# A change to a kernel

A Trainium2 kernel in raw Bass. Each change is traced through the code before it is run; then its result is given, and at the end why.

## The inputs

The reference program's inputs, by name, type and shape:

~~~text
x: float32 [4, 512, 256]
ctx_1024: float32 [4, 64, 256]
condB_tau: float32 [4]
fside_BxS2_0: float32 [4, 64]
condB_pt: float32 [4]
_lenS2: int32 [4]
L0_xcond_Wq: float32 [256, 256]
L0_xcond_bq: float32 [256]
L0_xcond_Wk: float32 [256, 256]
L0_xcond_bk: float32 [256]
L0_xcond_Wv: float32 [256, 256]
L0_xcond_bv: float32 [256]
L0_xcond_Wo: float32 [256, 256]
L0_xcond_bo: float32 [256]
L0_ffn_gate_w: float32 [256, 8]
L0_ffn_w1: float32 [8, 256, 1024]
L0_ffn_w2: float32 [8, 1024, 256]
L1_xcond_Wq: float32 [256, 256]
L1_xcond_bq: float32 [256]
L1_xcond_Wk: float32 [256, 256]
L1_xcond_bk: float32 [256]
L1_xcond_Wv: float32 [256, 256]
L1_xcond_bv: float32 [256]
L1_xcond_Wo: float32 [256, 256]
L1_xcond_bo: float32 [256]
L1_ffn_router_w: float32 [256, 8]
L1_ffn_router_b: float32 [8]
L1_ffn_routed_w1: float32 [8, 256, 128]
L1_ffn_routed_w3: float32 [8, 256, 128]
L1_ffn_routed_w2: float32 [8, 128, 256]
L1_ffn_shared_w1: float32 [2, 256, 128]
L1_ffn_shared_w3: float32 [2, 256, 128]
L1_ffn_shared_w2: float32 [2, 128, 256]
L2_xcond_W_a: float32 [256, 256]
L2_xcond_W_c: float32 [256, 512]
L2_ffn_gate_w: float32 [8, 256]
L2_ffn_gate_b: float32 [8]
L2_ffn_W1: float32 [8, 256, 1024]
L2_ffn_b1: float32 [8, 1024]
L2_ffn_W2: float32 [8, 1024, 256]
L2_ffn_b2: float32 [8, 256]
L3_xcond_Wq: float32 [256, 256]
L3_xcond_bq: float32 [256]
L3_xcond_Wk: float32 [256, 256]
L3_xcond_bk: float32 [256]
L3_xcond_Wv: float32 [256, 256]
L3_xcond_bv: float32 [256]
L3_xcond_Wo: float32 [256, 256]
L3_xcond_bo: float32 [256]
L3_ffn_router_gate: float32 [256, 8]
L3_ffn_gate_w: float32 [8, 256, 1024]
L3_ffn_up_w: float32 [8, 256, 1024]
L3_ffn_down_w: float32 [8, 1024, 256]
~~~

## The kernel

This version passes the check below. Parts that the changes do not touch are left out, as marked.

~~~python
import math
from contextlib import ExitStack
import numpy as np
import concourse.bass as bass
from concourse import mybir
FP32 = mybir.dt.float32
FP32R = mybir.dt.float32r
BF16 = mybir.dt.bfloat16
I32 = mybir.dt.int32
ALU = mybir.AluOpType
ACT = mybir.ActivationFunctionType
AX = mybir.AxisListType
P = 128
B, SEQ, D = 4, 512, 256
T = B * SEQ
TILES = T // P
TPB = SEQ // P
DC = D // P
HEADS, DK = 16, 16
HPC = HEADS // DC
PAIRS = HEADS // 2
KEYS = 64
VW = 2 * DK + 2
E = 8
F = 1024
FC = F // P
FPAIRS = FC // 2
HID = 128
SHARED = 2
E_ALL = E + SHARED
SLOTS = 256
# ... lines 32 to 37 stand in the diff
WINDOW, DEV_POW = 16.0, 128.0
BANK = 512
LOWEST = -3.0e38
ARENA = 15360
class Signal:
    def __init__(self, semaphore, base):
        self.sem, self.base = semaphore, base
    def __call__(self, n):
        return self.sem, self.base + n
class Chain:
    def __init__(self, eng, sig, base=0):
        self.eng, self.sig, self.base, self.n = eng, sig, base, 0
    def add(self, ins):
        self.n += 1
        ins.then_inc(self.sig.sem, 1)
    def wait(self):
        self.eng.wait_ge(*self.sig(self.base + self.n))
    def link(self, ins):
        self.add(ins)
        self.wait()
# ... lines 58 to 60 left out
class Stage:
    def __init__(self, sync, gpsimd, scalar, vector, tensor):
        self.sync, self.gpsimd, self.scalar, self.vector, self.tensor = sync, gpsimd, scalar, vector, tensor
def build(nc, io, out, stages=8):
    with ExitStack() as ctx:
        def sb(name, shape, dt=FP32):
            return ctx.enter_context(nc.sbuf_tensor(name, shape, dt))
        sems, begins = {}, {}
        def signal(name, total, first=1):
            if name not in sems:
                sems[name] = [ctx.enter_context(nc.semaphore(name)), first]
                begins[name] = first
            entry = sems[name]
            entry[1] += total
            return Signal(entry[0], entry[1] - total)
# ... lines 76 to 78 left out
        before = sb("before", [P, P], BF16)
        ones_bf = sb("ones_bf", [P, P], BF16)
        head_of = sb("head_of", [P, HPC])
        rank_of = sb("rank_of", [P, E])
        key_no = sb("key_no", [P, KEYS])
        tile_no = sb("tile_no", [P, NT])
        step_no = sb("step_no", [P, KMAX])
        neg_half = sb("neg_half", [P, TPB])
# ... lines 87 to 93 stand in the diff
        var_eps = sb("var_eps", [P, TPB])
        rstd = sb("rstd", [P, TPB])
        scrap = sb("scrap", [P, 1])
        with ExitStack() as shared:
            def at_sb(name, shape, dt=FP32):
                return shared.enter_context(nc.sbuf_tensor(name, shape, dt))
            def both(name, *shape):
                names = "abcd"[:len(shape)]
                t = at_sb(name, [P, 2, int(np.prod(shape))], FP32R)
                if len(shape) == 1:
                    return [t[:, z, :] for z in range(2)]
                return [t[:, z, :].rearrange(f"p ({' '.join(names)}) -> p {' '.join(names)}",
                                             **dict(zip(names[1:], shape[1:]))) for z in range(2)]
            kbd = both("kbd", DC, B, HPC * KEYS)
            vbd = both("vbd", PAIRS * P)
            wp = [both(f"w{k}", DC, D) for k in "kvqo"]
            ctxp = both("ctx_parts", DC, B, 2, KEYS)
# ... lines 111 to 114 left out
            rows = at_sb("rows", [33, 4 * D], FP32R)
            ones33 = at_sb("ones33", [33, 2 * P], FP32R)
            rows_raw = at_sb("rows_raw", [33, 3 * D])
            w_raw_t = at_sb("w_raw", [P, 4, DC, D])
            w_raw = [w_raw_t[:, n] for n in range(4)]
            zero_one = at_sb("zero_one", [P, 2, 256])
            kt_t, kt_low_t = at_sb("kt", [P, DC, B * KEYS]), at_sb("kt_low", [P, DC, B * KEYS])
            kt_high_t = at_sb("kt_high", [P, DC, B * KEYS], FP32R)
            kt, kt_low, kt_high = kt_t[:, :, :], kt_low_t[:, :, :], kt_high_t[:, :, :]
            probs_t, top_t = at_sb("probs", [P, 2, HEADS * KEYS]), at_sb("top", [P, 2, HEADS])
            probs, top = ([z[:, n, :] for n in range(2)] for z in (probs_t, top_t))
            xnb_t = at_sb("xnb", [P, 2, 2, D])
            xnb = [xnb_t[:, n] for n in range(2)]
            total_t, inverse_t = at_sb("sums", [P, 2, HEADS]), at_sb("inverse", [P, 2, HEADS])
# ... lines 129 to 134 stand in the diff
            v = arena[0:parts, at:at + n]
            if len(shape) == 1:
                return v
            names = "abcd"[:len(shape)]
            return v.rearrange(f"p ({' '.join(names)}) -> p {' '.join(names)}",
                               **dict(zip(names[1:], shape[1:])))
        w_parts = sb("w_parts", [P, 20480], FP32R)
        h_parts = sb("h_parts", [P, 8192], FP32R)
        xT_parts = sb("xT_parts", [P, 2048], FP32R)
# ... lines 144 to 173 stand in the diff
                    g.sem_inc(semaphore, begins[name])
            g.memset(delta_q[:, :, :], 0.0).then_inc(s_memset.sem, 1)
            g.memset(ident[:, :], 0.0).then_inc(s_memset.sem, 1)
            g.memset(before[:, :], 1.0).then_inc(s_memset.sem, 1)
            g.memset(head_of[:, :], 1.0).then_inc(s_memset.sem, 1)
            g.memset(ones_row[:, :], 1.0).then_inc(s_memset.sem, 1)
# ... lines 180 to 187 stand in the diff
                            base=0, pattern=[[1, P]], channel_multiplier=-1).then_inc(s_const.sem, 1)
            g.affine_select(out=head_of[:, :], in_=head_of[:, :], compare_op=ALU.is_ge, fill=0.0,
                            base=0, pattern=[[-DK, HPC]], channel_multiplier=1).then_inc(s_const.sem, 1)
# ... lines 191 to 197 stand in the diff
        def vector(v):
            v.wait_ge(*s_in(IN_DMAS * 16))
# ... lines 200 to 218 stand in the diff
            ch.wait()
            v.memset(scrap[:, :], 0.0)
            for j in range(TPB):
                ch.add(v.bn_aggr(moments[:, j, :], stats[:, j, :]))
            ch.wait()
            v.tensor_scalar(var_eps[:, :], moments[:, :, 1], EPS, None, ALU.add).then_inc(s_var.sem, 1)
            v.wait_ge(*s_rstd(i + 1))
            for j in range(TPB):
                v.tensor_scalar(dst[:, j, :], tile_of(i, j), moments[:, j, 0:1], rstd[:, j:j + 1],
                                ALU.subtract, ALU.mult).then_inc(s_norm.sem, 1)
        def tile_of(i, j):
            return x[:, bass.ds(i * TPB + j, 1), :].rearrange("p a d -> p (a d)")
# ... lines 231 to 234 left out
        UNITS = T // UNIT
        PASSES = ((0, 0), (0, 1), (1, 0))
        def attention(L, x_before, x_here=None, mixture=None):
            gather, add, s_comb = mixture or (None, None, None)
            LINKS = 4 + 2
            io_w = {k: io[f"L{L}_xcond_W{k}"] for k in "kvqo"}
# ... lines 241 to 251 left out
            s_var, s_rstd, s_norm = signal("attn_variance", UNITS), signal("attn_rstd", UNITS), signal("attn_normed", TILES)
            s_xT_ps, s_xhi, s_xT = (signal(f"attn_xT_{k}", UNITS) for k in ("in_psum", "high", "split"))
# ... lines 254 to 275 left out
            def first(i):
# ... lines 277 to 281 left out
            def sync(sp):
# ... lines 283 to 289 left out
                for at in (0, 32):
                    for n, k in enumerate("qvo"):
                        sp.dma_start(rows_raw[at:at + 1, n * D:(n + 1) * D],
                                     io[f"L{L}_xcond_b{k}"].rearrange("(o d) -> o d", o=1)).then_inc(s_w.sem, 16)
# ... lines 294 to 337 left out
            def tensor(t_eng):
# ... lines 339 to 384 left out
                def step(i, k):
# ... lines 386 to 421 left out
                    if has(s + 3):
                        u = s + 3
                        t.wait_ge(*s_norm(2 * u + 2))
# ... lines 425 to 429 left out
                        ins.then_inc(s_xT_ps.sem, 1)
# ... lines 431 to 445 left out
            def scalar(a):
# ... lines 447 to 451 left out
                for z in range(2):
                    a.copy(vbd[z].rearrange("p (g n) -> p g n", g=4),
                           zero_one[:, 0, :].unsqueeze(1).to_broadcast([P, 4, 256])).then_inc(s_clear.sem, 1)
                a.wait_ge(*s_w(11 * 16))
                a.copy(rows[:, 0:D], delta_q[:, :, :].rearrange("p b k -> p (b k)")).then_inc(s_rows.sem, 1)
                a.copy(rows[:, D:4 * D], rows_raw[:, :]).then_inc(s_high.sem, 1)
# ... lines 458 to 463 left out
                def spread_values(b):
                    for z in range(2):
                        of = vp[z][:, bass.ds(b, 1), :].rearrange("p a (c j two k) -> p (a c) j two k", c=DC, j=4, two=2)
                        to = vbd[z].rearrange("p (c j m) -> p c j m", c=DC, m=P)
                        for j in range(4):
                            for half in range(2):
                                keys, at = slice(64 * half, 64 * half + 64), (2 * j + half) * DK
                                a.copy(to[keys, :, j, at:at + DK], of[keys, :, j, half, :]).then_inc(s_vbd.sem, 1)
# ... lines 472 to 482 left out
                def step(i, k):
# ... lines 484 to 508 left out
                    if has(s + 3):
                        u = s + 3
                        a.wait_ge(*s_xT_ps(u + 1))
# ... lines 512 to 516 left out
            def vector(v):
# ... lines 518 to 524 left out
                low(rows[32:33, D:4 * D], rows_raw[32:33, :], rows[32:33, D:4 * D]).then_inc(s_low.sem, 1)
# ... lines 526 to 531 left out
                for oc in range(DC):
                    v.scalar_tensor_tensor(kt[:, oc, :].rearrange("p (b k) -> p b k", b=B),
                                           bank(0)[:, oc * 256:(oc + 1) * 256].rearrange("p (b k) -> p b k", b=B),
                                           small[:, oc:oc + 1], tau_q[:, :].unsqueeze(2).to_broadcast([P, B, KEYS]),
                                           ALU.add, ALU.mult).then_inc(s_kt.sem, 1)
# ... lines 537 to 550 left out
                def invert(u, n):
                    v.wait_ge(*s_exp(2 * u + n + 1))
                    v.reduce_sum(total[n], probs[n].rearrange("p (h k) -> p h k", k=KEYS), AX.X).then_inc(s_sum.sem, 1)
# ... lines 554 to 562 left out
                def step(i, k):
# ... lines 564 to 578 left out
                    if has(s + 3):
                        u = s + 3
                        ch.wait()
                        v.wait_ge(*s_norm(2 * u))
# ... lines 583 to 585 left out
                        ch.wait()
# ... lines 587 to 596 left out
                    if has(s + 3):
                        u = s + 3
                        v.wait_ge(*s_rstd(u + 1))
                        v.wait_ge(*s_xT_ps(none_if_first(u - 1)))
                        for n in range(2):
                            v.tensor_scalar(xnb[k % 2][:, n, :], x_tile(2 * u + n), moments[:, n, 0:1], rstd[:, n:n + 1],
                                            ALU.subtract, ALU.mult).then_inc(s_norm.sem, 1)
# ... lines 604 to 631 left out
            return Stage(sync, gpsimd, scalar, vector, tensor), [s_x(TILES)]
        raw = [view(k * 2048, 2048) for k in range(3)]
        x_rows = view(6144, 2, SB, D)
        y_rows = view(7168, 2, SB, D)
        h_raw = view(8192, 2, 2 * SLOTS)
        h_gate = view(9216, 2, 2 * SLOTS)
        work = [view(7168 + k * TILES * E, TILES, E) for k in range(16)]
# ... lines 639 to 641 left out
        xn = view(11264, TILES, D)
# ... lines 643 to 647 left out
        slot_f = sb("slot_f", [P, 2, TILES])
        slot = sb("slot", [P, 2, TILES], I32)
        expert_f = sb("expert_f", [1, NT])
        expert = sb("expert", [1, NT], I32)
        counts = sb("counts", [P, 8, E])
        limit = sb("limit", [P, E], I32)
        tries = sb("tries", [P, 3, E], I32)
# ... lines 655 to 661 stand in the diff
            s_var, s_rstd, s_norm = signal("variance", B), signal("rstd", B), signal("route_normed", TILES)
            s_xT_ps, s_xT = signal("route_xT_in_psum", B), signal("route_xT", 2 * B)
            s_lg_ps, s_lg = signal("route_logits_in_psum", B), signal("route_logits", 1)
            s_less, s_exp = signal("route_shifted", 1), signal("route_exp", 1)
# ... lines 666 to 676 stand in the diff
                for i in range(B):
                    g.wait_ge(*s_var(i + 1))
                    g.tensor_tensor(rstd16[:, of_batch(i)], var_eps16[:, of_batch(i)], neg_half[:, :], ALU.pow)\
                        .then_inc(s_rstd.sem, 1)
            def tensor(t):
                t.wait_ge(*s_w(16 * (2 if bias is not None else 1)))
                wait_all(t, x_before)
                def logits(i):
                    t.wait_ge(*s_xT(2 * i + 2))
                    for j in range(TPB):
                        o = bank(4)[:, (TPB * i + j) * E:(TPB * i + j + 1) * E]
                        for c in range(DC):
                            ins = t.matmul(o, route_xT[:, i % 2, c, j * P:(j + 1) * P], router_w[:, c, :], start=(c == 0),
                                           stop=(c == DC - 1 and bias is None))
                        if bias is not None:
                            ins = t.matmul(o, ones_row[:, :], router_b[:, :], start=False, stop=True)
                    ins.then_inc(s_lg_ps.sem, 1)
                for i in range(B):
                    if i >= 2:
                        t.wait_ge(*s_xT(2 * i - 2))
                    for j in range(TPB):
                        t.wait_ge(*s_norm(TPB * i + j + 1))
                        for c in range(DC):
                            ins = t.transpose(bank(2 * (i % 2) + c)[:, j * P:(j + 1) * P],
                                              xn[:, TPB * i + j, c * P:(c + 1) * P], ident[:, :])
                    ins.then_inc(s_xT_ps.sem, 1)
                    if i >= 1:
                        logits(i - 1)
                logits(B - 1)
                if L == 1:
                    return
                t.wait_ge(*s_mask(1))
# ... lines 709 to 714 stand in the diff
                             start=True, stop=True).then_inc(s_count.sem, 1)
                if SEARCH:
                    t.wait_ge(*s_mask(SEARCH + 2))
                    t.matmul(bank(3)[:, 0:256], before[:, :], masks_bf[:, :, :, :], start=True, stop=True)
                    t.matmul(bank(4)[:, 0:256], ones_bf[:, :], masks_bf[:, :, :, :],
                             start=True, stop=True).then_inc(s_count.sem, 1)
            def scalar(a):
                for i in range(B):
                    a.wait_ge(*s_xT_ps(i + 1))
# ... lines 724 to 728 left out
                if L == 1:
                    a.activation(tile_rows[0][:, :], tile_rows[0][:, :], ACT.Exp).then_inc(s_exp.sem, 1)
                else:
                    a.activation(work[0], work[0], ACT.Exp).then_inc(s_exp.sem, 1)
            def per_tile(row):
                return row.unsqueeze(2).to_broadcast([P, TILES, E])
            def vector(v):
                ch = Chain(v, s_ch)
                def moments_of(i):
                    for n in range(TPB * i, TPB * i + TPB):
                        ch.add(v.bn_stats(stats16[:, n, :], x[:, n, :]))
                    ch.wait()
                    for n in range(TPB * i, TPB * i + TPB):
                        ch.add(v.bn_aggr(moments16[:, n, :], stats16[:, n, :]))
                    ch.wait()
                    v.tensor_scalar(var_eps16[:, of_batch(i)], moments16[:, of_batch(i), 1], EPS, None, ALU.add).then_inc(s_var.sem, 1)
                moments_of(0)
                for i in range(B):
# ... lines 747 to 749 left out
                    for n in range(TPB * i, TPB * i + TPB):
                        v.tensor_scalar(xn[:, n, :], x[:, n, :], moments16[:, n, 0:1], rstd16[:, n:n + 1],
                                        ALU.subtract, ALU.mult).then_inc(s_norm.sem, 1)
# ... lines 753 to 757 left out
                if L != 1:
                    ch.link(v.reduce_max(top_row, values, AX.X))
                    v.tensor_tensor(values, values, per_tile(top_row), ALU.subtract).then_inc(s_less.sem, 1)
# ... lines 761 to 780 left out
                if L == 1:
                    v.tensor_tensor(top_row, best[:, 1, :], best[:, 0, :], ALU.subtract).then_inc(s_less.sem, 1)
# ... lines 783 to 791 left out
                if L == 1:
                    ch.link(v.memset(gates[:, :, :], 1.0))
                    v.tensor_tensor(gates[:, :, 0:E], work[4], work[5], ALU.add).then_inc(s_slot.sem, 1)
                    v.wait_ge(*s_slot(1))
                    return
                def over_tiles():
# ... lines 798 to 805 left out
                    ch.link(v.tensor_tensor(b, a, bank(4)[:, 0:256].rearrange("p (c t e) -> p c t e", c=2, e=E), ALU.subtract))
# ... lines 807 to 812 left out
                number, tiles, end, other, first = (counts[:, k, :] for k in range(5))
                ch.link(v.tensor_tensor(number, total[:, 0, TILES - 1, :], total[:, 1, TILES - 1, :], ALU.add))
                more = work[0].rearrange("p t e -> p (t e)")[:, 0:E * KMAX].rearrange("p (e k) -> p e k", k=KMAX)
                ch.link(v.tensor_tensor(more, number.unsqueeze(2).to_broadcast([P, E, KMAX]),
                                        step_no[:, :].unsqueeze(1).to_broadcast([P, E, KMAX]), ALU.is_gt))
# ... lines 818 to 824 left out
                end = a
                ch.link(v.tensor_tensor(first, end, tiles, ALU.subtract))
                ch.link(v.tensor_scalar(first, first, float(SLOTS), None, ALU.mult))
                ch.link(v.tensor_tensor(work[1], place[:, 0, :, :], place[:, 1, :, :], ALU.add))
                ch.link(v.tensor_tensor(work[2], work[1], first.unsqueeze(1).to_broadcast([P, TILES, E]), ALU.add))
# ... lines 830 to 840 stand in the diff
                    ch.link(v.tensor_tensor(kept, masks[:, :, :, :], place, ALU.mult))
                    ch.link(v.reduce_sum(slot_f[:, :, :], kept, AX.X))
                    ch.link(v.scalar_tensor_tensor(best[:, :, :], slot_f[:, :, :], CAP - 0.5, best[:, :, :], ALU.is_lt, ALU.mult))
                if L == 3:
                    gate, over, at_limit = work[4], work[6], work[7]
                    ch.link(v.memset(limit[:, :], 0))
                    passed = view(7168 + 8 * TILES * E, 3, TILES, E)
                    for n in range(SEARCH):
# ... lines 849 to 851 left out
                        ch.wait()
                        ch.link(v.tensor_tensor(passed, gate.unsqueeze(1).to_broadcast([P, 3, TILES, E]),
                                                tries[:, :, :].bitcast(FP32).unsqueeze(2).to_broadcast([P, 3, TILES, E]),
# ... lines 855 to 859 left out
                        ch.link(v.tensor_scalar(counts[:, 0:3, :], bank(5)[:, 0:3 * E].rearrange("p (k e) -> p k e", e=E),
                                                CAP3 - 0.5, float(1 << shift), ALU.is_gt, ALU.mult))
                        with nc.allow_low_precision("one of four multiples of a power of two"):
                            ch.link(v.reduce_sum(tries[:, 0, :], counts[:, 0:3, :].rearrange("p k e -> p e k"), AX.X))
                        ch.link(v.tensor_tensor(limit[:, :], limit[:, :], tries[:, 0, :], ALU.bitwise_or))
                    limit_f = limit[:, :].bitcast(FP32).unsqueeze(1).to_broadcast([P, TILES, E])
                    ch.add(v.tensor_tensor(over, gate, limit_f, ALU.is_gt))
                    ch.link(v.tensor_tensor(at_limit, gate, limit_f, ALU.is_equal))
# ... lines 868 to 872 left out
                    ch.link(v.tensor_scalar(room, total[:, 0, TILES - 1, :], -1.0, float(CAP3), ALU.mult, ALU.add))
                    ch.link(v.tensor_tensor(work[3], place[:, 1, :, :], room.unsqueeze(1).to_broadcast([P, TILES, E]), ALU.is_lt))
                    ch.link(v.tensor_tensor(work[5], work[3], at_limit, ALU.mult))
                    ch.link(v.tensor_tensor(work[3], work[5], over, ALU.add))
                    kept = view(7168 + 12 * TILES * E, 2, TILES, E)
                    ch.link(v.tensor_tensor(kept, masks[:, :, :, :], work[3].unsqueeze(1).to_broadcast([P, 2, TILES, E]), ALU.mult))
                    ch.link(v.reduce_sum(slot_f[:, :, :], kept, AX.X))
                    ch.link(v.tensor_tensor(best[:, :, :], best[:, :, :], slot_f[:, :, :], ALU.mult))
            return Stage(sync, gpsimd, scalar, vector, tensor), [s_slot(1)]
        def moe(L, kind, w1, w2, w3=None, b1=None, b2=None, routed=None):
            lead = 0 if w3 is not None else 1
            w_ins = [w1] + ([w3] if w3 is not None else [])
# ... lines 885 to 891 left out
                         for u in range(lead + 1)]
            h_part = [[h_parts[:, (2 * u + q) * 2048:(2 * u + q + 1) * 2048].rearrange("p (c s) -> p c s", c=FC)
                       for q in range(2)] for u in range(2)]
            x_part = [[xT_parts[:, (2 * u + q) * 512:(2 * u + q + 1) * 512].rearrange("p (c s) -> p c s", c=DC)
                       for q in range(2)] for u in range(2)]
# ... lines 897 to 907 stand in the diff
            s_split = [signal(f"moe_w_split{m}", 2 * NT, first=2) for m in range(n_in)]
            s_split2 = signal("moe_w2_split", 2 * NT, first=2)
            s_xT_ps = [signal(f"moe_xT_in_psum{u}", half[u]) for u in range(2)]
            s_xhi, s_xsplit = signal("moe_x_high", NT), signal("moe_x_split", NT)
            s_hps = signal("moe_h_in_psum", FPAIRS * NT)
            s_act = signal("moe_activated", FPAIRS * NT)
            s_gated = signal("moe_gated", FPAIRS * NT if kind == "swiglu" else 0)
            s_hhi, s_hsplit = signal("moe_h_high", FPAIRS * NT), signal("moe_h_split", FPAIRS * NT)
            s_mm2 = [signal(f"moe_mm2{u}", half[u]) for u in range(2)]
            s_y = [signal(f"moe_y_in_sbuf{u}", half[u]) for u in range(2)]
            s_stored = [signal(f"moe_y_stored{u}", 16 * half[u], first=0) for u in range(2)]
            s_yfree = [signal(f"moe_y_buffer_free{u}", half[u]) for u in range(2)]
            def none_if_first(n):
                return max(n, 0) if isinstance(n, int) else n
            def exists(t):
                return not isinstance(t, int) or 0 <= t < NT
            def tiles(eng, step):
                pairs = (NT - 2) // 2
# ... lines 926 to 930 left out
                for t in range(2 * pairs, NT):
                    step(t, t % 2, t // 2)
            def sync(sp):
                wait_all(sp, routed)
                def expert_of(t):
                    return sp.value_load(expert[0:1, bass.ds(t, 1)] if not isinstance(t, int) else expert[0:1, t:t + 1],
                                         min_val=0, max_val=E - 1)
                def load_in(t, e, h):
                    for m in range(n_in):
                        sp.wait_ge(*s_split[m](none_if_first(2 * t - 1 + h)))
                        sp.dma_start(raw[m][:, h * F:(h + 1) * F],
                                     w_ins[m][bass.ds(e, 1), h * P:(h + 1) * P, :].rearrange("a p f -> p (a f)"))\
                            .then_inc(s_raw[m][h].sem, 16)
                def load_out(t, e, h):
                    sp.wait_ge(*s_split2(none_if_first(2 * t - 1 + h)))
# ... lines 946 to 960 stand in the diff
                        sp.wait_ge(*s_mm2[u](it))
                        sp.dma_start(b2_buf[:, u, :], b2[bass.ds(e, 1), :]).then_inc(s_b2[u].sem, 16)
                for t in range(3):
                    if t > 0 and t - 1 < 1 + lead:
                        e = expert_of(t - 1)
                        for h in range(2):
                            load_out(t - 1, e, h)
# ... lines 968 to 976 stand in the diff
                        e_out = expert_of(t + 1 + lead)
                    if exists(t + 3):
                        e_in = expert_of(t + 3)
                    for h in range(2):
                        if exists(t + 1 + lead):
                            load_out(t + 1 + lead, e_out, h)
                        if exists(t + 3):
                            load_in(t + 3, e_in, h)
# ... lines 985 to 1000 stand in the diff
                    g.wait_ge(*s_stored[u](16 * (it + 1)))
                    g.sem_inc(s_yfree[u].sem, 1)
                tiles(g, step)
            def tensor(t_eng):
                def product(o, pairs, first, last):
                    (ah, al), (bh, bl) = pairs
                    t_eng.matmul(o, ah, bh, start=first, stop=False)
# ... lines 1008 to 1014 stand in the diff
                            o = bank(6)[:, c * SLOTS + s * P:c * SLOTS + (s + 1) * P]
                            ins = t_eng.transpose(o, x_rows[:, u, s, c * P:(c + 1) * P], ident[:, :])
                    ins.then_inc(s_xT_ps[u].sem, 1)
                def hidden(t, u, it):
                    for m in range(n_in):
                        t_eng.wait_ge(*s_split[m](2 * t + 2))
                    t_eng.wait_ge(*s_xsplit(t + 1))
                    for p in range(FPAIRS):
                        for m in range(n_in):
                            k = p if n_in == 1 else 2 * m + p % 2
                            if n_in == 1 and (not isinstance(t, int) or t > 0):
                                t_eng.wait_ge(*s_act(FPAIRS * (t - 1) + p + 1))
                            if n_in == 2 and (not isinstance(t, int) or t > 0 or p >= 2):
                                t_eng.wait_ge(*(s_act, s_gated)[m](FPAIRS * t + p - 1))
                            for q in range(2):
                                f = 2 * p + q
                                for c in range(DC):
                                    ins = product(bank(k)[:, q * SLOTS:(q + 1) * SLOTS],
# ... lines 1033 to 1035 left out
                def output(t, u, it):
                    t_eng.wait_ge(*s_split2(2 * t + 2))
                    t_eng.wait_ge(*s_y[u](it))
                    if b2 is not None:
                        t_eng.wait_ge(*s_b2[u](16 * (it + 1)))
                    for s in range(SB):
                        o = bank(4 + u)[:, s * D:(s + 1) * D]
                        for f in range(FC):
                            if s == 0 and f % 2 == 0:
                                t_eng.wait_ge(*s_hsplit(FPAIRS * t + f // 2 + 1))
# ... lines 1046 to 1061 left out
            def scalar(a):
# ... lines 1063 to 1080 left out
                def high_x(t, u, it):
                    a.wait_ge(*s_xT_ps[u](it + 1))
                    a.copy(x_part[u][0], bank(6).rearrange("p (c s) -> p c s", c=DC)).then_inc(s_xhi.sem, 1)
                def activate(t, u, it, p):
                    a.wait_ge(*s_hps(FPAIRS * t + p + 1))
                    first = isinstance(t, int) and t == 0 and p < 2
# ... lines 1087 to 1101 left out
                def evict(t, u, it):
                    a.wait_ge(*s_mm2[u](it + 1))
                    a.wait_ge(*s_yfree[u](it))
                    a.copy(y_rows[:, u, :, :], bank(4 + u).rearrange("p (s d) -> p s d", s=SB)).then_inc(s_y[u].sem, 1)
# ... lines 1106 to 1133 left out
            def vector(v):
# ... lines 1135 to 1148 left out
                def low_x(t, u, it):
                    v.wait_ge(*s_xhi(t + 1))
                    v.tensor_tensor(x_part[u][1], bank(6).rearrange("p (c s) -> p c s", c=DC),
                                    x_part[u][0].bitcast(FP32), ALU.subtract).then_inc(s_xsplit.sem, 1)
# ... lines 1153 to 1164 left out
                def low_h(t, u, it, p):
                    hi, lo = (h_part[u][z][:, 2 * p:2 * p + 2, :].rearrange("p c s -> p (c s)") for z in range(2))
                    v.wait_ge(*s_hhi(FPAIRS * t + p + 1))
                    v.tensor_tensor(lo, h_raw[:, p % 2, :], hi.bitcast(FP32), ALU.subtract).then_inc(s_hsplit.sem, 1)
# ... lines 1169 to 1203 left out
        def combine():
            s_back = [signal(f"moe_gathered{k}", 16 * GATHERS * (UNITS // RING), first=0) for k in range(RING)]
            s_comb = signal("moe_combined", GATHERS * UNITS)
            def gather(g, u):
                if u >= RING:
                    g.wait_ge(*s_comb(GATHERS * (u - RING + 1)))
                for n in range(GATHERS):
                    tile, c = 2 * u + n // 2, n % 2
                    g.indirect_dma_start(out=y_back[:, GATHERS * (u % RING) + n, :], out_offset=None, in_=ys,
                                         in_offset=bass.IndirectOffsetOnAxis(ap=slot[:, c, tile:tile + 1], axis=0))\
                        .then_inc(s_back[u % RING].sem, 16)
            def add(v, u):
                v.wait_ge(*s_back[u % RING](16 * GATHERS * (u // RING + 1)))
                for c in range(2):
                    if c == 1:
                        v.wait_ge(*s_comb(GATHERS * u + 2))
                    for t in range(2):
                        v.scalar_tensor_tensor(x[:, 2 * u + t, :], y_back[:, GATHERS * (u % RING) + 2 * t + c, :],
                                               best[:, c, 2 * u + t:2 * u + t + 1], x[:, 2 * u + t, :],
                                               ALU.mult, ALU.add).then_inc(s_comb.sem, 1)
            return gather, add, s_comb
        def combine_and_store(before):
            gather, add, s_comb = combine()
# ... lines 1227 to 1241 left out
        def dense_experts(routed_w, shared_w, routed, x_before):
# ... lines 1243 to 1254 left out
            s_blk, s_xT_ps, s_xhi, s_xlo = (signal("dense_block", B), signal("dense_xT_in_psum", B),
# ... lines 1256 to 1273 left out
            def tensor(t):
# ... lines 1275 to 1278 left out
                with t.Fori(0, B) as i:
# ... lines 1280 to 1284 left out
                    ins.then_inc(s_xT_ps.sem, 1)
# ... lines 1286 to 1308 left out
            def scalar(a):
# ... lines 1310 to 1312 left out
                with a.Fori(0, B) as i:
                    a.copy(xnb, xn[:, bass.ds(TPB * i, TPB), :]).then_inc(s_blk.sem, 1)
                    a.wait_ge(*s_xT_ps(i + 1))
# ... lines 1316 to 1322 left out
            def vector(v):
                for k in range(3):
                    v.wait_ge(*s_high(k + 1))
                    v.tensor_tensor(part[k][1], raw_w[k], part[k][0].bitcast(FP32), ALU.subtract).then_inc(s_low.sem, 1)
                with v.Fori(0, B) as i:
                    for c in range(DC):
                        v.wait_ge(*s_xhi(2 * i + c + 1))
                        v.tensor_tensor(xp[1][:, c, :], bank(6 + c), xp[0][:, c, :].bitcast(FP32),
                                        ALU.subtract).then_inc(s_xlo.sem, 1)
# ... lines 1332 to 1343 left out
                    def add(e):
                        n = i * E_ALL + e
                        v.wait_ge(*s_y(n + 1))
                        for j in range(TPB):
                            if e:
                                v.wait_ge(*s_add(TPB * (n - 1) + j + 1))
                            v.scalar_tensor_tensor(tile_of(i, j),
                                                   bank(4 + 2 * (e % 2) + j // 2)[:, (j % 2) * D:(j % 2 + 1) * D],
                                                   gates[:, bass.ds(TPB * i + j, 1), e], tile_of(i, j),
                                                   ALU.mult, ALU.add).then_inc(s_add.sem, 1)
# ... lines 1354 to 1360 left out
        def local_attention(x_before):
# ... lines 1362 to 1381 left out
            s_var, s_rstd, s_norm = signal("variance", B), signal("rstd", B), signal("local_normed", TILES)
            s_xT_ps, s_xT, s_q_ps, s_q = (signal(f"local_{k}", n * B) for k, n in
# ... lines 1384 to 1388 left out
            def sync(sp):
# ... lines 1390 to 1393 left out
                sp.dma_start(centre, io["condB_pt"].to_broadcast([P, B])).then_inc(s_w.sem, 16)
                sp.dma_start(lens[:, :], io["_lenS2"].to_broadcast([P, B])).then_inc(s_w.sem, 16)
# ... lines 1396 to 1398 left out
            def tensor(t):
                t.wait_ge(*s_w(16 * 5))
                t.wait_ge(*s_wlo(2))
                def transposes(i):
                    t.wait_ge(*s_xlo(2 * i))
                    for j in range(TPB):
                        t.wait_ge(*s_norm(TPB * i + j + 1))
                        for c in range(DC):
                            ins = t.transpose(bank(c)[:, j * P:(j + 1) * P], xnb[:, j, c * P:(c + 1) * P], ident[:, :])
                    ins.then_inc(s_xT_ps.sem, 1)
# ... lines 1409 to 1452 left out
            def scalar(a):
# ... lines 1454 to 1458 left out
                def tokens(i):
                    a.wait_ge(*s_xT_ps(i + 1))
# ... lines 1461 to 1471 left out
                for i in range(B):
# ... lines 1473 to 1479 left out
                    a.copy(alignT, bank(5)[0:KEYS, :]).then_inc(s_aT.sem, 1)
# ... lines 1481 to 1489 left out
            def vector(v):
# ... lines 1491 to 1499 left out
                pre.wait()
# ... lines 1501 to 1503 left out
                pre.wait()
                pre.link(v.tensor_scalar(masked, keep, -1.0, 1e9, ALU.add, ALU.mult))
                v.tensor_tensor(gauss, gauss, gauss, ALU.mult).then_inc(s_dist.sem, 1)
                v.wait_ge(*s_gauss(1))
                for n, (w, parts_of) in enumerate(((wa, wap), (wc, wcp))):
                    v.wait_ge(*s_whi(n + 1))
                    v.tensor_tensor(parts_of[1], w, parts_of[0].bitcast(FP32), ALU.subtract).then_inc(s_wlo.sem, 1)
                ch = pre
                def normalise(i):
                    v.wait_ge(*s_xT_ps(i))
# ... lines 1514 to 1524 left out
                for i in range(B):
# ... lines 1526 to 1535 left out
                    v.tensor_tensor(align, align, of_row(top), ALU.subtract).then_inc(s_less.sem, 1)
# ... lines 1537 to 1540 left out
                    v.tensor_tensor(align, align, of_batch(gauss), ALU.mult).then_inc(s_al.sem, 1)
# ... lines 1542 to 1544 left out
                    v.tensor_tensor(contextT[1], bank(6, 2).rearrange("p (c s) -> p c s", c=DC),
                                    contextT[0].bitcast(FP32), ALU.subtract).then_inc(s_clo.sem, 1)
# ... lines 1547 to 1570 left out
        for L in range((stages + 1) // 2):
# ... lines 1572 to 1627 left out
~~~

## The check

Each version is built for the chip and then run in the instruction-level simulator with its race detector on. The run must end, and the outputs must be finite and agree with the reference within bounds. A version can fail by a data race, a semaphore race, a deadlock, NaN or inf, wrong values, a read of memory that it has not written, or a refusal by the build. The simulator fills memory that was never written with NaN and refuses most reads of bytes that still belong to an earlier tile.

## Change 1, to the kernel above

~~~diff
--- before.py
+++ after.py
@@ -32,6 +32,7 @@
 SB = SLOTS // P
 KMAX = T // SLOTS
 NT = (2 * T + E * (SLOTS - 1)) // SLOTS
+BLOCKS = NT * SB
 CAP = math.ceil(1.25 * T * 2 / E)
 CAP3 = int(1.25 * ((T * 2 + E - 1) // E))
 EPS = 1e-5
@@ -87,7 +88,12 @@
         ctxT = sb("ctxT", [P, DC, B, 2, KEYS])
         tau_q = sb("tau_q", [P, B])
         delta_q = sb("delta_q", [33, B, KEYS])
-        zeros = sb("zeros", [P, D])
+        lo_no = sb("lo_no", [P, P])
+        block_no = sb("block_no", [P, BLOCKS])
+        row_no = sb("row_no", [P, 1])
+        token_tile_no = sb("token_tile_no", [P, TILES])
+        ids = sb("ids", [P, BLOCKS], I32)
+        ids_now = sb("ids_now", [P, 2, SB], I32)
         small = sb("small", [P, 16])
         stats = sb("stats", [P, TPB, 6])
         moments = sb("moments", [P, TPB, 2])
@@ -129,6 +135,12 @@
             total, inverse = ([z[:, n, :] for n in range(2)] for z in (total_t, inverse_t))
             y_back_t = at_sb("y_back", [P, 16, D])
             y_back = y_back_t[:, :, :]
+        with ExitStack() as shared:
+            def at_sb(name, shape, dt=FP32):
+                return shared.enter_context(nc.sbuf_tensor(name, shape, dt))
+            lo_hot = at_sb("lo_hot", [P, 2, TILES, P], BF16)
+            block_hot = at_sb("block_hot", [P, 2, TILES, BLOCKS], BF16)
+            block_value = at_sb("block_value", [P, 2, TILES, 2, BLOCKS], BF16)
         arena = sb("arena", [P, ARENA])
         def view(at, *shape, parts=P):
             n = int(np.prod(shape))
@@ -144,30 +156,24 @@
         psum = ctx.enter_context(nc.psum_tensor("psum", [P, 8 * BANK], FP32))
         def bank(b, n=1):
             return psum[:, b * BANK:(b + n) * BANK]
-        xs = nc.dram_tensor("xs_scratch", (NT * SLOTS, D), FP32).ap()
+        xn_rows = nc.dram_tensor("xn_scratch", (T, D), FP32).ap()
         ys = nc.dram_tensor("ys_scratch", (NT * SLOTS, D), FP32).ap()
         IN_DMAS = 3 + 2 * DC
-        ROWS = P * 8
-        zero_dmas = -(-NT * SLOTS // ROWS)
         s_in, s_x_in = signal("shared_inputs", 16 * IN_DMAS), signal("x_input", 16)
-        s_memset, s_const = signal("memset", 9), signal("constants", 8)
-        s_scaled, s_zeroed = signal("scaled_inputs", 2), signal("slots_zeroed", 16 * zero_dmas)
+        s_memset, s_const = signal("memset", 8), signal("constants", 12)
+        s_scaled = signal("scaled_inputs", 2)
         def sync(sp):
             for c in range(DC):
                 for twice in range(2):
                     sp.dma_start(ctxT[:, c, :, twice, :], io["ctxT"][c * P:(c + 1) * P, :].rearrange("p (b k) -> p b k", b=B))\
                         .then_inc(s_in.sem, 16)
             sp.dma_start(tau_q[:, :], io["condB_tau"].to_broadcast([P, B])).then_inc(s_in.sem, 16)
-            sp.wait_ge(*s_memset(9))
+            sp.wait_ge(*s_memset(8))
             for row in (0, 32):
                 sp.dma_start(delta_q[row:row + 1, :, :], io["fside_BxS2_0"].rearrange("(o b) k -> o b k", o=1))\
                     .then_inc(s_in.sem, 16)
-        def load_x_and_clear_slots(sp):
+        def load_tokens(sp):
             sp.dma_start(x[:, :, :], io["x"].rearrange("b (t p) d -> p (b t) d", p=P)).then_inc(s_x_in.sem, 16)
-            for n in range(zero_dmas):
-                rows = min(ROWS, NT * SLOTS - n * ROWS)
-                sp.dma_start(xs[n * ROWS:n * ROWS + rows, :].rearrange("(p r) d -> p r d", p=P),
-                             zeros[:, :].unsqueeze(1).to_broadcast([P, rows // P, D])).then_inc(s_zeroed.sem, 16)
         def gpsimd(g):
             for name, (semaphore, _) in sems.items():
                 if begins[name]:
@@ -180,8 +186,7 @@
             g.memset(ones_bf[:, :], 1.0).then_inc(s_memset.sem, 1)
             g.memset(neg_half[:, :], -0.5).then_inc(s_memset.sem, 1)
             g.memset(small[:, :], 0.0).then_inc(s_memset.sem, 1)
-            g.memset(zeros[:, :], 0.0).then_inc(s_memset.sem, 1)
-            g.wait_ge(*s_memset(9))
+            g.wait_ge(*s_memset(8))
             g.affine_select(out=ident[:, :], in_=ident[:, :], compare_op=ALU.not_equal, fill=1.0,
                             base=0, pattern=[[-1, P]], channel_multiplier=1).then_inc(s_const.sem, 1)
             g.affine_select(out=before[:, :], in_=before[:, :], compare_op=ALU.is_gt, fill=0.0,
@@ -191,7 +196,10 @@
             g.wait_ge(*s_const(3))
             g.affine_select(out=head_of[:, :], in_=head_of[:, :], compare_op=ALU.is_ge, fill=0.0,
                             base=DK - 1, pattern=[[DK, HPC]], channel_multiplier=-1).then_inc(s_const.sem, 1)
-            for t, pattern, base in ((rank_of, [[-1, E]], E), (key_no, [[1, KEYS]], 0),
+            g.iota(row_no[:, :], pattern=[[0, 1]], base=0, channel_multiplier=1,
+                   allow_small_or_imprecise_dtypes=True).then_inc(s_const.sem, 1)
+            for t, pattern, base in ((lo_no, [[1, P]], 0), (block_no, [[P, BLOCKS]], 0),
+                                     (token_tile_no, [[1, TILES]], 0), (rank_of, [[-1, E]], E), (key_no, [[1, KEYS]], 0),
                                      (tile_no, [[1, NT]], 0), (step_no, [[SLOTS, KMAX]], 0)):
                 g.iota(t[:, :], pattern=pattern, base=base, channel_multiplier=0,
                        allow_small_or_imprecise_dtypes=True).then_inc(s_const.sem, 1)
@@ -200,19 +208,19 @@
             v.tensor_scalar(tau_q[:, :], tau_q[:, :], 1.0 / math.sqrt(DK), None, ALU.mult).then_inc(s_scaled.sem, 1)
             v.tensor_scalar(delta_q[:, :, :], delta_q[:, :, :], 1.0 / math.sqrt(DK), None, ALU.mult).then_inc(s_scaled.sem, 1)
             v.wait_ge(*s_scaled(2))
-            v.wait_ge(*s_const(8))
+            v.wait_ge(*s_const(12))
         def tensor(t):
             t.wait_ge(*s_in(IN_DMAS * 16))
-            t.wait_ge(*s_const(8))
+            t.wait_ge(*s_const(12))
             t.wait_ge(*s_scaled(2))
         def scalar(a):
             a.wait_ge(*s_in(IN_DMAS * 16))
             a.wait_ge(*s_scaled(2))
-            a.wait_ge(*s_const(8))
+            a.wait_ge(*s_const(12))
         def nothing(eng):
             pass
         start = Stage(sync, gpsimd, scalar, vector, tensor)
-        load_x = Stage(load_x_and_clear_slots, nothing, nothing, nothing, nothing)
+        load_x = Stage(load_tokens, nothing, nothing, nothing, nothing)
         def norm_vector(v, ch, i, dst, s_var, s_rstd, s_norm):
             for j in range(TPB):
                 ch.add(v.bn_stats(stats[:, j, :], tile_of(i, j)))
@@ -655,7 +663,10 @@
         tile_rows = [sb(f"tile_row{k}", [P, TILES]) for k in range(3)]
         router_w = sb("router_w", [P, DC, E])
         router_b = sb("router_b", [1, E])
+        s_xn_out = signal("tokens_stored", 0)
         def router(L, weight, bias, x_before):
+            nonlocal s_xn_out
+            s_xn_out = signal("tokens_stored", 16 if L != 1 else 0)
             SEARCH = 15 if L == 3 else 0
             s_w = signal("route_weights", 16 * (2 if bias is not None else 1))
             s_ch = signal(f"route_chain{L}", 0)
@@ -666,11 +677,15 @@
             rounds = {0: 1, 1: 0, 2: 1, 3: SEARCH + 2}[L]
             s_mask, s_count = signal("route_masks", rounds), signal("route_counts", rounds)
             s_slot = signal("route_slots", 1)
+            s_hot, s_ids_ps = signal("route_one_hot", 2 if L != 1 else 0), signal("route_ids_in_psum", 1 if L != 1 else 0)
             def sync(sp):
                 wait_all(sp, x_before)
                 sp.dma_start(router_w[:, :, :], weight.rearrange("(c p) e -> p c e", p=P)).then_inc(s_w.sem, 16)
                 if bias is not None:
                     sp.dma_start(router_b[:, :], bias.rearrange("(o e) -> o e", o=1)).then_inc(s_w.sem, 16)
+                if L != 1:
+                    sp.wait_ge(*s_norm(TILES))
+                    sp.dma_start(xn_rows.rearrange("(t p) d -> p t d", p=P), xn[:, :, :]).then_inc(s_xn_out.sem, 16)
             def of_batch(i):
                 return slice(i * TPB, (i + 1) * TPB)
             def gpsimd(g):
@@ -709,6 +724,13 @@
                 t.matmul(bank(3)[:, 0:256], before[:, :], masks_bf[:, :, :, :], start=True, stop=True)
                 t.matmul(bank(4)[:, 0:256], ones_bf[:, :], masks_bf[:, :, :, :],
                          start=True, stop=True).then_inc(s_count.sem, 1)
+                for c in range(2):
+                    t.wait_ge(*s_hot(c + 1))
+                    for n in range(TILES):
+                        ins = t.matmul(bank(5)[:, 0:2 * BLOCKS], lo_hot[:, c, n, :],
+                                       block_value[:, c, n, :, :].rearrange("p v b -> p (v b)"),
+                                       start=(c == 0 and n == 0), stop=(c == 1 and n == TILES - 1))
+                ins.then_inc(s_ids_ps.sem, 1)
                 for n in range(SEARCH):
                     t.wait_ge(*s_mask(n + 2))
                     t.matmul(bank(5)[:, 0:3 * E], ones_bf[:, :], masks_bf[:, 0, 0:3, :],
@@ -830,11 +852,33 @@
                 ch.link(v.tensor_tensor(picked, masks[:, :, :, :], work[2].unsqueeze(1).to_broadcast([P, 2, TILES, E]), ALU.mult))
                 ch.link(v.reduce_sum(slot_f[:, :, :], picked, AX.X))
                 ch.link(v.tensor_copy(slot[:, :, :], slot_f[:, :, :]))
+                low_i = work[4 if L != 3 else 5].rearrange("p t e -> p (t e)")[:, 0:2 * TILES]
+                low_f = work[2].rearrange("p t e -> p (t e)")[:, 0:2 * TILES]
+                block_f = work[2].rearrange("p t e -> p (t e)")[:, 2 * TILES:4 * TILES]
+                flat_slot = slot[:, :, :].rearrange("p c t -> p (c t)")
+                ch.link(v.tensor_scalar(low_i.bitcast(I32), flat_slot, P - 1, None, ALU.bitwise_and))
+                ch.link(v.tensor_copy(low_f, low_i.bitcast(I32)))
+                ch.link(v.tensor_tensor(block_f, slot_f[:, :, :].rearrange("p c t -> p (c t)"), low_f, ALU.subtract))
+                for c in range(2):
+                    of = slice(c * TILES, (c + 1) * TILES)
+                    ch.link(v.tensor_tensor(block_hot[:, c, :, :], block_f[:, of].unsqueeze(2).to_broadcast([P, TILES, BLOCKS]),
+                                            block_no[:, :].unsqueeze(1).to_broadcast([P, TILES, BLOCKS]), ALU.is_equal))
+                    ch.add(v.tensor_scalar(block_value[:, c, :, 0, :], block_hot[:, c, :, :], row_no[:, 0:1], None, ALU.mult))
+                    ch.add(v.tensor_tensor(block_value[:, c, :, 1, :], block_hot[:, c, :, :],
+                                           token_tile_no[:, :].unsqueeze(2).to_broadcast([P, TILES, BLOCKS]), ALU.mult))
+                    ch.wait()
+                    v.tensor_tensor(lo_hot[:, c, :, :], low_f[:, of].unsqueeze(2).to_broadcast([P, TILES, P]),
+                                    lo_no[:, :].unsqueeze(1).to_broadcast([P, TILES, P]), ALU.is_equal).then_inc(s_hot.sem, 1)
                 ended = view(7168, NT, E, parts=1)
                 ch.link(v.tensor_tensor(ended, end[0:1, :].unsqueeze(1).to_broadcast([1, NT, E]),
                                         tile_no[0:1, :].unsqueeze(2).to_broadcast([1, NT, E]), ALU.is_le))
                 ch.link(v.reduce_sum(expert_f[:, :], ended, AX.X))
-                v.tensor_scalar(expert[:, :], expert_f[:, :], float(E - 1), None, ALU.min).then_inc(s_slot.sem, 1)
+                ch.link(v.tensor_scalar(expert[:, :], expert_f[:, :], float(E - 1), None, ALU.min))
+                v.wait_ge(*s_ids_ps(1))
+                tile_part = work[3].rearrange("p t e -> p (t e)")[:, 0:BLOCKS]
+                ch.link(v.tensor_copy(tile_part, bank(5)[:, BLOCKS:2 * BLOCKS]))
+                v.scalar_tensor_tensor(ids[:, :], tile_part, float(P), bank(5)[:, 0:BLOCKS], ALU.mult, ALU.add)\
+                    .then_inc(s_slot.sem, 1)
                 v.wait_ge(*s_slot(1))
                 if L == 2:
                     kept = view(7168 + 12 * TILES * E, 2, TILES, E)
@@ -897,11 +941,12 @@
             quarters2 = ((0,), (1,), (2,), (3,)) if lead else ((0, 1, 2, 3), (), (), ())
             quarters = ((0,), (1,), (2, 3), ())
             half = [(NT + 1 - u) // 2 for u in range(2)]
-            per_x = 16 * (2 if b1 is not None else 1)
-            s_disp = signal("moe_dispatched", 16 * 2 * TILES, first=0)
+            tokens_stored = s_xn_out
             s_raw = [[signal(f"moe_raw{m}_half{h}", 16 * NT) for h in range(2)] for m in range(n_in)]
             s_raw2 = [signal(f"moe_raw_w2_half{h}", 16 * NT) for h in range(2)]
-            s_xin = [signal(f"moe_x_in{u}", per_x * half[u]) for u in range(2)]
+            s_xin = [signal(f"moe_x_in{u}", 16 * SB * half[u], first=0) for u in range(2)]
+            s_now, s_here = signal("moe_ids_now", NT), signal("moe_ids_here", NT)
+            s_b1 = [signal(f"moe_b1_in{u}", 16 * half[u]) for u in range(2)] if b1 is not None else None
             s_b2 = [signal(f"moe_b2_in{u}", 16 * half[u]) for u in range(2)] if b2 is not None else None
             s_hi = [signal(f"moe_w_high{m}", 4 * NT) for m in range(n_in)]
             s_hi2 = signal("moe_w2_high", 4 * NT)
@@ -946,15 +991,12 @@
                     sp.dma_start(raw[2][:, h * F:(h + 1) * F].rearrange("p (c o) -> p c o", c=FC // 2),
                                  w2[bass.ds(e, 1), h * F // 2:(h + 1) * F // 2, :].rearrange("a (c p) o -> p (a c) o", p=P))\
                         .then_inc(s_raw2[h].sem, 16)
-                def load_x(t, u, it, e):
-                    sp.wait_ge(*s_xT_ps[u](it))
-                    sp.dma_start(x_rows[:, u, :, :], xs[bass.ds(t * SLOTS, SLOTS), :].rearrange("(s p) d -> p s d", p=P))\
-                        .then_inc(s_xin[u].sem, 16)
+                def load_b1(t, u, it, e):
                     if b1 is not None:
                         if not isinstance(t, int) or t > 1:
                             sp.wait_ge(*s_act(FPAIRS * (t - 1)))
                         sp.dma_start(b1_buf[:, u, :], b1[bass.ds(e, 1), :, :].rearrange("a p c -> p (a c)"))\
-                            .then_inc(s_xin[u].sem, 16)
+                            .then_inc(s_b1[u].sem, 16)
                 def load_b2(t, u, it):
                     if b2 is not None:
                         e = expert_of(t)
@@ -968,9 +1010,7 @@
                     e = expert_of(t)
                     for h in range(2):
                         load_in(t, e, h)
-                    if t == 0:
-                        sp.wait_ge(*s_disp(16 * 2 * TILES))
-                    load_x(t, t % 2, t // 2, e)
+                    load_b1(t, t % 2, t // 2, e)
                 load_b2(0, 0, 0)
                 def step(t, u, it):
                     if exists(t + 1 + lead):
@@ -985,16 +1025,26 @@
                         if h == 0 and exists(t + 1):
                             load_b2(t + 1, 1 - u, it + u)
                     if exists(t + 3):
-                        load_x(t + 3, 1 - u, it + 1 + u, e_in)
+                        load_b1(t + 3, 1 - u, it + 1 + u, e_in)
                 tiles(sp, step)
             def gpsimd(g):
-                g.wait_ge(*s_zeroed(16 * zero_dmas))
                 wait_all(g, routed)
-                for t in range(TILES):
-                    for c in range(2):
-                        g.indirect_dma_start(out=xs, out_offset=bass.IndirectOffsetOnAxis(ap=slot[:, c, t:t + 1], axis=0),
-                                             in_=xn[:, t, :], in_offset=None).then_inc(s_disp.sem, 16)
+                g.wait_ge(*tokens_stored(16))
+                def gather(t, u, it):
+                    g.wait_ge(*s_xT_ps[u](it))
+                    g.wait_ge(*s_xin[u](16 * SB * it))
+                    g.tensor_copy(ids_now[:, u, :], ids[:, bass.ds(t * SB, SB)]).then_inc(s_now.sem, 1)
+                    g.wait_ge(*s_now(t + 1))
+                    g.sem_inc(s_here.sem, 1)
+                    for n in range(SB):
+                        g.indirect_dma_start(out=x_rows[:, u, n, :], out_offset=None, in_=xn_rows,
+                                             in_offset=bass.IndirectOffsetOnAxis(ap=ids_now[:, u, n:n + 1], axis=0))\
+                            .then_inc(s_xin[u].sem, 16)
+                for t in range(3):
+                    gather(t, t % 2, t // 2)
                 def step(t, u, it):
+                    if exists(t + 3):
+                        gather(t + 3, 1 - u, it + 1 + u)
                     g.wait_ge(*s_y[u](it + 1))
                     g.dma_start(ys[bass.ds(t * SLOTS, SLOTS), :].rearrange("(s p) d -> p s d", p=P),
                                 y_rows[:, u, :, :]).then_inc(s_stored[u].sem, 16)
@@ -1008,7 +1058,9 @@
                     t_eng.matmul(o, ah, bl, start=False, stop=False)
                     return t_eng.matmul(o, al, bh, start=False, stop=last)
                 def transposes(t, u, it):
-                    t_eng.wait_ge(*s_xin[u](per_x * (it + 1)))
+                    t_eng.wait_ge(*s_xin[u](16 * SB * (it + 1)))
+                    if b1 is not None:
+                        t_eng.wait_ge(*s_b1[u](16 * (it + 1)))
                     t_eng.wait_ge(*s_xsplit(t))
                     for s in range(SB):
                         for c in range(DC):
~~~

### Trace

1. Hunks in order.
- Constants: `BLOCKS = NT * SB`.
- Constant tiles: `zeros` goes; `lo_no`, `block_no`, `row_no`, `token_tile_no`, `ids`, `ids_now` come.
- A second `shared` stack: `lo_hot`, `block_hot`, `block_value` in bf16, placed before `arena`.
- DRAM: `xs` becomes `xn_rows`. Zeroing DMAs and `s_zeroed` go. Memset count goes 9 to 8, constants 8 to 12.
- Router: `s_xn_out`, `s_hot`, `s_ids_ps`; sync stores `xn`; tensor runs 32 matmuls into bank 5; vector builds the one-hots and `ids`.
- MoE: scatter and `load_x` are replaced by `gather` on gpsimd; `s_disp` goes; `s_now`, `s_here`, `s_b1` come; `s_xin` is resized with `first=0`.

2. Sizes. NT = (4096 + 8·255)//256 = 23, so BLOCKS = 46. New permanent bytes per partition: 512 + 184 + 4 + 64 + 184 + 16 = 964, against 1024 removed. Rounded up to 32 bytes each they are 512+192+32+64+192+32 = 1024, so permanent space does not grow. The second stack is 8192 + 2944 + 5888 = 17024 bytes, and it is released before `arena` (61440 bytes) is allocated, so it adds no peak.

3. Constant counts. Memsets: delta_q, ident, before, head_of, ones_row, ones_bf, neg_half, small make 8. Constants: four affine_selects, `row_no`, then seven loop iotas make 12. Vector, tensor and scalar all wait for 12. The new tables are therefore written before any read.

4. Does the released stack collide? It lies over the first 4256 floats of `arena`, which are `raw[0]`, `raw[1]` and the start of `raw[2]`, and over attention's first buffers such as `kbd`. Weight loads start after `wait_all(sp, routed)`, which is `s_slot(1)`. That increment follows `v.wait_ge(*s_ids_ps(1))`, raised by the last matmul reading `lo_hot`. The loads come after all readers. Writes of `lo_hot` follow the router's normalisation, which depends on attention's finished x. Printed router views sit at 7168 to 9216 (`work`) and 11264 onward (`xn`). Some views at lines 639 to 647 are left out.

5. Signal bases. `signal("tokens_stored", 0)` makes start 1, matched by `g.sem_inc(semaphore, begins[name])`. Router 0 returns base 1, and `tokens_stored(16)` waits for 17 after one DMA of 16. Router 1 adds 0. Router 2 has base 17 and waits for 33; router 3 has base 33 and waits for 49. `moe` copies `s_xn_out` at its own call, and `nonlocal` names a variable of `build`.

6. Token store. `sp.wait_ge(*s_norm(TILES))` covers all 16 writes of `xn`. Row t·128+p receives `xn[p, t]`. Can the store meet gathers of an earlier layer in `xn_rows`? Those gathers finished before the transposes that waited `s_xin`, and the later x depends on them.

7. One-hot arithmetic. `slot & 127` gives lo; `block_f` is slot_f − low_f = 128·block, and `block_no` steps by 128, so `is_equal` selects the block. Each value is exact in bf16 (at most 127 and 15). The matmul contracts over the 128 token partitions: out[lo, 0:46] sums row numbers, out[lo, 46:92] tile numbers. Slots are unique, so each sum has at most one term; empty slots give 0, a valid row. `ids = tile*128 + row` matches the row layout of step 6.

8. Vector ordering. `low_i` to `low_f` to `block_f` to `block_hot` are linked. The two `block_value` halves are added, then `ch.wait()` precedes the `lo_hot` instruction whose increment lets PE start. `low_f` and `block_f` occupy work[2]; `ended` takes 184 floats over work[0] and work[1], so neither is overwritten. `tile_part` is in work[3]. In L = 3, `gate` is work[4] and the scratch moves to work[5]; work[3] and work[5] are written there before being read. Where `place` sits is left out.

9. PSUM. Group in bank 5: `start` only at c=0, n=0, and 92 columns fit 512. Under the Trainium skill's PSUM page the opening matmul clears the bank's bits and the rest overwrite or add, so every element holds the sum. SEARCH rounds reuse bank 5 after `s_mask(n + 2)`, raised after vector waited `s_slot(1)`, hence after the read. The combining instruction has one PSUM tensor input, `bank(5)[:, 0:BLOCKS]`, since `tile_part` was copied to SBUF first. That respects the one-PSUM-input rule.

10. Did `expert` lose its signal? It is now a `ch.link`, waited before the final `s_slot` increment on the same engine.

11. Gather by hand. t=0: waits at bases pass, copies ids columns 0 and 1, waits `s_now(1)`, issues two DMAs, 32 on `s_xin[0]`. t=1 uses u=1. t=2 (u=0, it=1) waits `s_xT_ps[0](1)` and `s_xin[0](32)`, so neither `x_rows[:, 0]` nor the offset words are still in use. In the loop, t=7 (u=1, it=3): gather(10, 0, 5), and 10//2 = 5. Last: step 19 gathers 22 (u=0, it=11); steps 20 to 22 gather none. Totals: 12·32 and 11·32, matching `half`. The Q7 copy is waited before the descriptors read it, satisfying the GPSIMD warning on consecutive Pool instructions. `s_here` is incremented 23 times and no printed line waits on it.

12. Could gpsimd now deadlock, since gather(t+3) precedes storing y(t)? It needs transposes(t+1), whose x was gathered at step t−2 and which needs `s_xsplit(t+1)`, tile t's split. Even if PE runs output(t) first, that needs evict(t−2), which needs the store of t−4, already done. No cycle appears. The PE step order is left out, but an order needing y(t) stored before transposes(t+1) would need output(t+2) first.

13. Removed waits. `load_b1` lost `s_xT_ps[u](it)`. Is `b1_buf` still protected? `s_act(FPAIRS * (t - 1))` means tile t−2 is fully activated, so PE has also passed its `s_b1` wait; increments of different trips cannot mix. PE waits `s_b1` before transposing, so activations still follow the bias. Removing zeroing and `s_disp` removes only uses of `xs`.

14. Weighing. No fault follows from the printed lines. The riskiest access is the bf16 one-hot set aliasing `raw`, closed by `v.wait_ge(*s_ids_ps(1))` before `s_slot`. What remains is arena views and semaphore total, in unseen lines, and the integer immediate of `bitwise_and`. The forecast is that it passes.

Verdict before the run: it passes the check (chance of passing: 77 in 100).

### Result

The version passed the check.

## Why change 1 passed

A near version deadlocked:

~~~text
DeadlockException: Deadlock detected!
simulate(): machine quiescent with 50 timeline(s) still parked — deadlock:
  core 0 I-12882: parked on SemWait { wait: SyncWait { sync_type: semaphore, id: 156, ant_name: Some("route_one_hot"), wait_mode: sem_ge_imm, wait_value: Some(6), wait_reg: None }, receive_overhead_ns: 29 }
  core 0 I-
~~~

From that version to this one:

~~~diff
--- before.py
+++ after.py
@@ -678,5 +678,5 @@
             s_mask, s_count = signal("route_masks", rounds), signal("route_counts", rounds)
             s_slot = signal("route_slots", 1)
-            s_hot, s_ids_ps = signal("route_one_hot", 2), signal("route_ids_in_psum", 1)
+            s_hot, s_ids_ps = signal("route_one_hot", 2 if L != 1 else 0), signal("route_ids_in_psum", 1 if L != 1 else 0)
             def sync(sp):
                 wait_all(sp, x_before)
~~~

The change most easily breaks where a named semaphore is shared by all four routers. `signal` adds each call's total to the next call's base, so every unit reserved must really be incremented. In router 1 none are: `tensor` returns at `if L == 1` before the one-hot matmuls, and `vector` returns before the `lo_hot` instructions and the `ids` wait. The line that keeps this right is `signal("route_one_hot", 2 if L != 1 else 0), signal("route_ids_in_psum", 1 if L != 1 else 0)`.

The bases of `route_one_hot` are then 1 for router 0 and 3 for routers 1 and 2. Router 2's first wait is for 4, which its first `lo_hot` increment reaches.

The near version reserved 2 for router 1 as well, so router 2's base was 5 and `s_hot(1)` asked for 6. Router 0 leaves the value at 3 and router 2 can raise it only to 5. The message shows this: `route_one_hot` parked at wait value 6. `route_ids_in_psum` would likewise have asked for 4 with at most 3 reachable; the printed part of the message does not show that wait.

The rule comes from the code of `signal`, and the message agrees. That miscount would stall a chip's semaphore wait too; no chip run is shown.

The trace in hindsight. The forecast was right. The step that should have decided it is missing: step 5 counted the bases of `tokens_stored` through router 3, "Router 1 adds 0", but `s_hot` and `s_ids_ps`, named in step 1, never got that count. Step 14 closed on `v.wait_ge(*s_ids_ps(1))` without checking that its target is reachable after router 1, and ranked the aliasing of `raw` as riskiest instead.

Step 5 relied on the left-out calls for the order of `moe` and router; steps 4 and 8 relied on left-out views, and step 12 on a left-out PE order. The pass settles the build doubts, the integer immediate of `bitwise_and` and the semaphore total, and shows no deadlock in that run.

To carry over. When a change adds cumulative semaphores to a stage that some layers leave early, recount for every layer that the units reserved equal the increments made, and compute the first wait of the layer after the early return.
